# A change to a kernel

A Trainium2 kernel in raw Bass. Each change is traced through the code before it is run; then its result is given, and at the end why.

## The inputs

From the reference program:

~~~python
kernel_name = 'mk_seq_preln_d1_jaxref_r4_0ed402'
~~~

The reference program's inputs, by name, type and shape:

~~~text
L0_attn_x: float32 [4, 1024, 256]
L0_attn_Wq: float32 [256, 256]
L0_attn_bq: float32 [256]
L0_attn_Wk: float32 [256, 256]
L0_attn_bk: float32 [256]
L0_attn_Wv: float32 [256, 256]
L0_attn_bv: float32 [256]
L0_attn_Wo: float32 [256, 256]
L0_attn_bo: float32 [256]
L0_ffn_norm_weight: float32 [256]
L0_ffn_gate_weight: bfloat16 [8, 256]
L0_ffn_gate_bias: bfloat16 [8]
L0_ffn_mlp1_weight: bfloat16 [8, 512, 256]
L0_ffn_mlp1_bias: bfloat16 [8, 512]
L0_ffn_mlp2_weight: bfloat16 [8, 256, 256]
L0_ffn_mlp2_bias: bfloat16 [8, 256]
~~~

## The kernel

This version passes the check below. Parts that the changes do not touch are left out, as marked.

~~~python
from contextlib import ExitStack
import concourse.bass as bass
from concourse import mybir
FP32 = mybir.dt.float32
FP32R = mybir.dt.float32r
BF16 = mybir.dt.bfloat16
INT32 = mybir.dt.int32
ALU = mybir.AluOpType
ACT = mybir.ActivationFunctionType
AX_X = mybir.AxisListType.X
P = 128
B, L, E = 4, 1024, 256
H, HD = 16, 16
NE, TOPK, FI = 8, 2, 256
LIMIT, ALPHA, EPS = 7.0, 1.702, 1e-5
CT = E // P
TT = L // P
HG = 4
NG = H // HG
KT = L // P
STEPS = NG * KT
C = 512
# ... lines 23 to 44 stand in the diff
    EXPERTS = {}
    def place(table, half, *stages):
        table.setdefault(divmod(half, 2), []).extend(stages)
    FIRST = {"stats1": 1, "rstd1": 1, "xn": 4, "x_next": 8, "xT0": 7, "xT1": 8, "qk0": 10, "qk1": 12}
    for table, at in ((AHEAD, AT), (PREP_FIRST, FIRST)):
        for st in ("x_next", "stats1", "rstd1", "xn"):
            place(table, at[st], (st, 0))
        for a in range(2):
            place(table, at[f"xT{a}"], ("xT", a))
    for table, at in ((PREP, {}), (PREP_FIRST, FIRST)):
# ... lines 55 to 61 stand in the diff
        for st in ("gmax", "guard", "flag"):
            place(table, h + AT["length"] + AT[st], (st, 0))
    for st in ("x1_in", "wo_0", "x1_b", "stats2", "rstd2", "xc", "ss", "ms", "rrms", "nf", "nfT", "logits", "gates1", "etop",
               "gates2", "combT"):
        place(POST, AT[st], (st, 0))
    for a in range(2):
# ... lines 68 to 83 stand in the diff
    for l in EXPERTS.values():
        l.sort(key=lambda e: (ORDER.index(e[0]), e[1]))
    LAST_IN, POST_END = {}, {k: [e for e in l if e[0] not in ("x1_in", "x1_b")] for k, l in POST.items()}
    for st, h in (("x1_in", 43), ("x1_b", 55)):
        place(LAST_IN, h, (st, 0))
    HEAD = [("stats1", 0, 0), ("rstd1", 0, 0), ("xn", 0, 0), ("x_in", 0, 1), ("early", 0, 0), ("xT", 0, 0), ("xT", 1, 0)]
    for i in range(4 * NCH + 1):
        tile = [(j % 4, j // 4) for j in (i, i - 1, i - 2)]
        if i < 4 * NCH:
            HEAD += [("qk", *tile[0])]
        if i:
            HEAD += [("part1", *tile[1])]
        if i < 4 * NCH:
            HEAD += [("rope", *tile[0])]
        if i:
            HEAD += [("r1", *tile[1])]
        if i >= 2:
            HEAD += [("length", *tile[2])]
# ... lines 102 to 108 stand in the diff
            HEAD += [("stats1", 0, 1), ("rstd1", 0, 1)]
        if i == 1:
            HEAD += [("xn", 0, 1), ("x_next", 0, 1), ("weights", 0, 0)]
        if i % 4 in (1, 2):
            HEAD += [("v", i % 4 - 1, i // 4)]
        if i == 3:
# ... lines 115 to 121 stand in the diff
        def __init__(self):
            self.n, self.last = 0, None
        def stages(self, b, n, step, place, prep, post, late):
            todo = []
            after, before, before2 = (b + 1, n), ((b, n - 1) if n else (b - 1, NCH - 1)), (b - 1, n)
# ... lines 127 to 154 left out
    with ctx:
        def sb(name, shape, dt):
            return ctx.enter_context(nc.sbuf_tensor(name, shape, dt))
        def ps(name, shape, dt):
            return ctx.enter_context(nc.psum_tensor(name, shape, dt))
        def sem(name):
# ... lines 161 to 169 stand in the diff
        bqk_sb = sb("bqk_sb", [P, 4], FP32)
        wv_sb = sb("wv_sb", [P, CT, E], FP32)
        bv_sb = sb("bv_sb", [P, E], FP32)
        wo_sb = sb("wo_sb", [P, CT, E], FP32)
        bo_sb = sb("bo_sb", [P, E], FP32)
        nw_sb = sb("nw_sb", [P, E], FP32)
# ... lines 176 to 191 left out
        X = sb("X", [P, TC, E], FP32)
        xn = sb("xn", [P, TC, E], FP32)
        xnT = sb("xnT", [P, CT, C], FP32)
# ... lines 195 to 213 stand in the diff
        nf = sb("nf", [P, TC, E], BF16)
        x2b = sb("x2b", [P, TC, E], BF16)
        nfT = sb("nfT", [P, CT, C], BF16)
        acc = sb("acc", [P, TC, E], FP32)
        combT = sb("combT", [2 * NE, C], FP32R)
        W1 = sb("W1", [P, 2, CT, 2 * FI], BF16)
        W2b = sb("W2b", [P, 2, CT * E], BF16)
        W2 = sb("W2", [P, 2, CT * E], FP32R)
# ... lines 222 to 224 left out
        l_sb = sb("l_sb", [P, 2, C], FP32)
        th_sb = sb("th_sb", [P, 2, C], FP32)
        act_sb = sb("act_sb", [P, 2, C], FP32)
# ... lines 228 to 242 left out
        S = ps("S", [P, 2, 2 * C], FP32)
        OP = ps("OP", [P, C], FP32)
        A = ps("A", [P, C], FP32)
        BB = ps("BB", [P, C], FP32)
        D = ps("D", [P, C], FP32)
        c_ld, c_late, c_set, c_set2, passed = (sem(n) for n in ("c_ld", "c_late", "c_set", "c_set2", "passed"))
# ... lines 249 to 259 stand in the diff
        st_ld = [sem("st_ld0"), sem("st_ld1")]
        s_done, exp_done, av_done = sem("s_done"), sem("exp_done"), sem("av_done")
        o_ev, o_w, o_r, sum_r, rec_s, rec_w, rec_r, on_s = (
            sem(n) for n in ("o_ev", "o_w", "o_r", "sum_r", "rec_s", "rec_w", "rec_r", "on_s"))
        x1_ld, x1_b, x1_s, stat2, aggr2, var2_s, rstd2_s, xc_s, ss_s, ms_s, rrms_s, nf_s, nfT_s = (
            sem(n) for n in ("x1_ld", "x1_b", "x1_s", "stat2", "aggr2", "var2_s", "rstd2_s", "xc_s", "ss_s", "ms_s",
                             "rrms_s", "nf_s", "nfT_s"))
        gating, dtop_s, etop_s, comb_s, combT_s, acc_s = (
            sem(n) for n in ("gating", "dtop_s", "etop_s", "comb_s", "combT_s", "acc_s"))
        w1_ld, w2_ld = [sem("w1_ld0"), sem("w1_ld1")], [sem("w2_ld0"), sem("w2_ld1")]
# ... lines 270 to 279 stand in the diff
        out_v = out.rearrange("b (n t p) c -> (b n) p t c", p=P, t=TC)
# ... lines 281 to 292 stand in the diff
                return x2b[:, 0:2, :].rearrange("p t c -> p (t c)")
            return sq[:, :]
        def turned(u, a):
            return g_sb[:, a % 2, :] if in_head(u) else sw[:, a % 2, :]
        def alone(u):
            return not looped(u) and u == B * NCH - 1
# ... lines 299 to 310 left out
        def wait_apart(engine, *waits):
            for signal, value in waits:
                engine.wait_ge(signal, value)
                engine.sem_inc(passed, 1)
# ... lines 315 to 339 left out
        def _(sp):
            loads = (
                (ident[:, :], ident_in), (wqk_sb[:, :, :], wqk.rearrange("(c p) n -> p c n", p=P)), (bqk_sb[:, :], bqk),
                (cos_sb[:, :], rope[0]), (sin_sb[:, :], rope[1]), (same_head_f[:, :], heads_in),
            )
            late = (
                (wv_sb[:, :, :], wv.rearrange("(c p) n -> p c n", p=P)), (bv_sb[:, :], bv[None, :].to_broadcast([P, E])),
                (wo_sb[:, :, :], wo.rearrange("(c p) n -> p c n", p=P)), (bo_sb[:, :], bo[None, :].to_broadcast([P, E])),
                (nw_sb[:, :], nw[None, :].to_broadcast([P, E])),
# ... lines 349 to 370 stand in the diff
                k, bank = filling[0], bank_of(filling)
                u = NCH * bb + n
# ... lines 373 to 392 stand in the diff
                    sp.dma_start(X1s[:, n, :, :], x_v[bass.ds(u, 1)].rearrange("o p t c -> (o p) t c")).then_inc(x1_ld, 16)
                elif st == "final":
                    sp.wait_ge(x2_s, 2 * (u + 1))
                    sp.dma_start(out_v[bass.ds(u, 1)].rearrange("o p t c -> (o p) t c"), acc[:, :, :]).then_inc(out_w, 16)
            def output_way(b, n, g, kt, place):
                u = NCH * b + n
                G = NG * u + g
                if (kt, place) == (0, 1):
                    sp.wait_ge(o_ev, G + 1)
                    sp.dma_start(o_scr[bass.ds(u, 1), g].rearrange("o p t -> (o p) t"), O[:, g % 2, :]).then_inc(o_w, 16)
                if (kt, place) == (1, 1):
                    wait_apart(sp, (o_w, 16 * (G + 1)))
                    for j in range(HG):
                        r = 32 * j + HD
                        sp.dma_start(sums_c[32 * j:32 * (j + 1), :],
                                     o_scr[bass.ds(u, 1), g, r:r + 1, :].rearrange("o h (j t) -> (o h j) t", t=16)).then_inc(sum_r, 16)
# ... lines 409 to 426 left out
            def attend(b, n, s, prep, aside, place=None):
                g, kt = divmod(s, KT)
# ... lines 429 to 438 left out
                if aside is not None and kt == KT - 1:
# ... lines 440 to 443 left out
                    elif prep:
                        wait_apart(sp, (s_done, done), *((scr_w[a], 32 * (b + 2)) for a in range(4)), (flag_s, b + 2))
                        with sp.If(flag_of(b + 1) < 1):
                            stack(b + 1, 0, g - 2, st_ld[g % 2], True)
            def turn(b):
                wait_apart(sp, *((scr_w[a], 32 * (b + 1)) for a in range(4)), (flag_s, b + 1), (m_zero, 16 * B))
                with sp.If(flag_of(b) > 0):
                    if isinstance(b, int) and b == 0:
                        wait_apart(sp, (st_ld[0], STACK), (st_ld[1], STACK))
                    else:
                        wait_apart(sp, (s_done, NCH * PAIRS * b))
                    for n in range(NCH):
                        for g in range(NG):
# ... lines 457 to 464 stand in the diff
                with sp.If(flag_of(b) < 1):
                    for slot in range(2):
                        sp.sem_inc(ex_ld[slot], 4 * EX_STACK)
                    sp.sem_inc(m_w, 16)
# ... lines 469 to 471 left out
            for dst, src in late:
                sp.dma_start(dst, src).then_inc(c_late, 16)
            run(sp, Beside(), stage, attend, lambda: None, turn)
            sp.wait_ge(out_w, 16 * B * NCH)
        @block.tensor
        def _(pe):
            mm = nc.tensor.matmul
# ... lines 479 to 482 left out
            def stage(st, a, bb, n, filling):
# ... lines 484 to 491 left out
                elif st == "xT":
                    pe.wait_ge(xn_s, TC * (u + 1))
                    for t in range(TC):
                        last = nc.tensor.transpose(bank[:, P * t:P * (t + 1)], xn[:, t, P * a:P * (a + 1)], ident[:, :])
                    last.then_inc(d_full, 1)
                elif st == "qk":
                    pe.wait_ge(xnT_s, 2 * (u + 1))
                    for c in range(CT):
                        last = mm(bank[:, :], wqk_sb[:, c, P * a:P * (a + 1)], xnT[:, c, :], start=c == 0, stop=c == CT - 1)
# ... lines 501 to 504 left out
                elif st == "guard" and n == NCH - 1:
                    pe.wait_ge(nsq_s, bb + 1)
                    for t in range(2):
                        last = nc.tensor.transpose(bank[0:1, P * t:P * (t + 1)], nsq2[:, t:t + 1], ident[:, :])
                    last.then_inc(d_full, 1)
                elif st == "v":
                    for t in range(2):
                        for c in range(CT):
                            last = mm(bank[:, E * t:E * (t + 1)], xnT[:, c, P * (2 * a + t):P * (2 * a + t + 1)], wv_sb[:, c, :],
# ... lines 514 to 523 left out
                elif st == "nfT":
# ... lines 525 to 527 left out
                    for c in range(CT):
                        for t in range(TC):
                            last = nc.tensor.transpose(bank[:, :].bitcast(BF16)[:, C * c + P * t:C * c + P * (t + 1)],
                                                       nf[:, t, P * c:P * (c + 1)], identb[:, :])
                    last.then_inc(d_full, 1)
                elif st == "logits":
                    pe.wait_ge(nfT_s, u + 1)
                    for t in range(TC):
                        for c in range(CT):
                            last = mm(bank[:, NE * t:NE * (t + 1)], nfT[:, c, P * t:P * (t + 1)], gate_sb[:, c, :],
                                      start=c == 0, stop=c == CT - 1)
                    last.then_inc(d_full, 1)
                elif st == "combT":
                    pe.wait_ge(comb_s, 4 * (u + 1))
                    for t in range(TC):
                        last = nc.tensor.transpose(bank[0:2 * NE, P * t:P * (t + 1)],
                                                   comb[:, t, :, :].rearrange("p a e -> p (a e)").bitcast(FP32), ident[:, :])
                    last.then_inc(d_full, 1)
                elif st == "b2":
                    pe.wait_ge(combT_s, u + 1)
                    for t in range(2):
                        tok = P * (2 * a + t)
                        last = mm(bank[:, E * t:E * (t + 1)], combT[:, tok:tok + P], b2f[:, :], start=True, stop=True)
# ... lines 551 to 557 left out
            def project_out(a, u, parts_in, bank):
                for t in range(2):
                    tok = P * (2 * a + t)
                    for c in parts_in:
                        last = mm(wo_bank(u, a, bank)[:, t, :], Op[:, c, tok:tok + P], wo_sb[:, c, :],
                                  start=c == 0, stop=c == CT - 1)
                return last
            def expert_up(f, u):
# ... lines 566 to 577 left out
                gate, linear, _ = expert_banks(u, f)
                for gl, bank in ((0, gate), (1, linear)):
# ... lines 580 to 583 left out
                    for c in range(CT):
                        last = mm(bank, W1[:, e % 2, c, FI * gl + P * it:FI * gl + P * (it + 1)], nfT[:, c, :],
                                  start=c == 0, stop=c == CT - 1)
                    last.then_inc(m1_mm, 1)
            def expert_down(m, u):
# ... lines 589 to 592 left out
                if alone(u) and m >= 2:
                    pe.wait_ge(m2_ev, 2 * (NF * u + m - 1))
                bank = expert_banks(u, m)[2]
                for q in range(2):
                    tok = P * (2 * hh + q)
                    if alone(u):
                        for it in range(2):
                            last = mm(bank[:, E * q:E * (q + 1)], hidden_of(u, 2 * e + it)[:, tok:tok + P],
                                      W2[:, e % 2, E * it:E * (it + 1)].bitcast(FP32), start=it == 0, stop=it == 1)
                        continue
                    for k in range(4):
                        it, part = k // 2, (act_hi, act_lo)[k % 2]
                        last = mm(bank[:, E * q:E * (q + 1)], part[:, e % 2, it, tok:tok + P], W2[:, e % 2, E * it:E * (it + 1)],
                                  start=k == 0, stop=k == 3)
                last.then_inc(m2_mm, 1)
            def scores(b, n, s, j2):
                g, kt = divmod(s, KT)
                u = NCH * b + n
                if j2 == 0 and kt == 0:
                    pe.wait_ge(st_ld[g % 2], STACK * (2 * u + g // 2 + 1))
# ... lines 613 to 621 stand in the diff
                u = NCH * b + n
                pe.wait_ge(exp_done, PAIRS * u + 2 * (s + 1))
                if n == 0 and g == 0:
                    pe.wait_ge(v_s, KT * b + kt + 1)
# ... lines 626 to 632 stand in the diff
                if aside is None:
                    return
                after = (b, n, s + 1) if s + 1 < STEPS else (b, n + 1, 0) if n + 1 < NCH else None
                if after:
                    scores(*after, 0)
                aside(0)
                if after:
                    scores(*after, 1)
                values(b, n, s)
                aside(1)
            def turn(b):
                wait_apart(pe, (flag_s, b + 1))
                flag = pe.value_load(exact_flag[0:1, bass.ds(b, 1)], min_val=0, max_val=1)
                with pe.If(flag > 0):
                    if not (isinstance(b, int) and b == 0):
                        wait_apart(pe, (exp_done, NCH * PAIRS * b))
# ... lines 649 to 668 stand in the diff
                    pe.sem_inc(ex_mm, 128)
                    pe.sem_inc(ex_t, 1)
                scores(b, 0, 0, 0)
                scores(b, 0, 0, 1)
            pe.wait_ge(c_ld, 16 * N_LOADS)
            run(pe, Beside(), stage, attend, lambda: None, turn)
        @block.scalar
        def _(act):
            def stage(st, a, bb, n, filling):
                k, bank = filling[0], bank_of(filling)
                u = NCH * bb + n
                if st == "xT" and a == 0:
                    act.wait_ge(d_full, k + 1)
                    nc.scalar.copy(xnT[:, 0, :], bank[:, :]).then_inc(xnT_s, 1)
                elif st == "qk":
                    act.wait_ge(d_full, k + 1)
                    if looped(u) or u or a >= 2:
                        act.wait_ge(qk_sw, 4 * u + a - 1)
                        act.wait_ge(qk_cos, 4 * u + a - 1)
                    nc.scalar.activation(qb[:, a % 2, :], bank[:, :], ACT.Identity, bias=bqk_sb[:, a:a + 1]).then_inc(qk_b, 1)
                elif st == "part1":
                    act.wait_ge(qk_rot, 4 * u + a + 1)
                    if in_head(u):
                        if u:
                            act.wait_ge(scr_w[a], 16 * u)
                    elif a < 2:
                        act.wait_ge(scr_w[a + 2], 16 * u)
                    else:
                        act.wait_ge(scr_w[a - 2], 16 * (u + 1))
                    nc.scalar.copy(parts_of(u, a)[:, 0, :], rot[:, a % 2, :]).then_inc(qk_p1, 1)
                    if in_head(u):
                        if u or a >= 2:
                            act.wait_ge(nrm_red, 4 * u + a - 1)
# ... lines 702 to 710 stand in the diff
                        if t:
                            act.wait_ge(ss_s, TC * u + t)
                        nc.scalar.activation(sqs[:, :], xc[:, n, t, :], ACT.Square, accum_out=ss[:, t:t + 1]).then_inc(ss_s, 1)
                elif st == "nfT":
                    act.wait_ge(d_full, k + 1)
                    nc.scalar.copy(nfT[:, :, :].rearrange("p c t -> p (c t)"), bank[:, :].bitcast(BF16)).then_inc(nfT_s, 1)
# ... lines 717 to 721 left out
                elif st == "up" and alone(u):
                    e, it = divmod(a, 2)
                    act.wait_ge(m1_mm, 2 * (NF * u + a) + 1)
                    act.wait_ge(act_s, NF * u + a - 1)
                    nc.scalar.activation(g_sb[:, a % 2, :], expert_banks(u, a)[0], ACT.Relu, bias=b1r[:, e, it:it + 1],
                                         scale=-1.0).then_inc(g_s, 1)
                    act.wait_ge(g_s, NF * u + a + 1)
# ... lines 729 to 762 left out
            def attend(b, n, s, prep, aside, place=None):
                g, kt = divmod(s, KT)
# ... lines 765 to 771 left out
                after = (b, n, s + 1) if s + 1 < STEPS else (b, n + 1, 0) if n + 1 < NCH else None
# ... lines 773 to 778 left out
            act.wait_ge(c_ld, 16 * N_LOADS)
            for slot in range(2):
                load_expert(slot)
            run(act, Beside(), stage, attend, lambda: None, lambda b: None)
        @block.gpsimd
        def _(pool):
            tt = nc.gpsimd.tensor_tensor
            def stage(st, a, bb, n, filling):
# ... lines 787 to 793 stand in the diff
                    tt(rstd1[:, :], var1[:, :], half_pow[:, :], ALU.pow).then_inc(rstd1_s, 1)
                elif st == "rope":
# ... lines 796 to 802 stand in the diff
                    tt(turned(u, a), turned(u, a), sin_sb[:, cols], ALU.mult).then_inc(qk_sin, 1)
                    if not in_head(u):
# ... lines 805 to 815 stand in the diff
                elif st == "rstd2":
                    pool.wait_ge(var2_s, u + 1)
                    tt(rstd2[:, :], var2[:, :], half_pow[:, :], ALU.pow).then_inc(rstd2_s, 1)
                elif st == "rrms":
                    pool.wait_ge(ms_s, u + 1)
                    tt(rrms[:, :], ms[:, :], half_pow[:, :], ALU.pow).then_inc(rrms_s, 1)
                elif st == "w2":
                    e, it = divmod(a, 2)
                    if it == 0:
                        wait_apart(pool, (w2_ld[e % 2], 16 * (4 * u + e // 2 + 1)))
                        if looped(u) or u or e >= 2:
                            wait_apart(pool, (m2_mm, NF * u + 2 * (e - 1)))
                        nc.gpsimd.tensor_scalar(W2[:, e % 2, :], W2b[:, e % 2, :], 1.0, 1.0, ALU.mult, ALU.mult).then_inc(w2_s, 1)
                elif st == "lo" and not alone(u):
                    e, it = divmod(a, 2)
                    if looped(u) or u or e >= 2:
                        pool.wait_ge(m2_mm, NF * u + 2 * (e - 1))
                    pool.wait_ge(hi_s, NF * u + a + 1)
                    tt(act_lo[:, e % 2, it, :], act_sb[:, a % 2, :], act_hi[:, e % 2, it, :].bitcast(FP32),
                       ALU.subtract).then_inc(lo_s, 1)
            def attend(b, n, s, prep, aside, place=None):
                g, kt = divmod(s, KT)
                if kt == 5 and place in (None, 0) and g % 2 == 0 and s < STEPS \
                        and not (isinstance(b, int) and b == 0 and n == 0 and g == 0):
                    u, c = (NCH * b + n, 0) if g else (NCH * b + n - 1, 1)
                    if b is not B or g == 0:
                        pool.wait_ge(rec_r, 64 * (NG * u + 2 * (c + 1)))
                        pool.wait_ge(o_r, 64 * (NG * u + 2 * (c + 1)))
                        tt(Op[:, c, :], Op[:, c, :], rec_b[:, :], ALU.mult).then_inc(on_s, 1)
# ... lines 845 to 850 stand in the diff
        def _(dve):
            v = nc.vector
            def constants():
                dve.wait_ge(c_late, 16 * N_LATE)
# ... lines 855 to 858 left out
                v.tensor_scalar(b1r[:, :, :], b1_sb[:, :, 0, :], -1.0, LIMIT, ALU.mult, ALU.add).then_inc(c_set2, 1)
# ... lines 860 to 869 left out
            def stage(st, a, bb, n, filling):
                k, bank = filling[0], bank_of(filling)
                u = NCH * bb + n
                if st == "early":
                    v.memset(V[:, :, :, HD:VW], 1.0).then_inc(c_set, 1)
                    dve.wait_ge(c_ld, 16 * N_LOADS)
# ... lines 876 to 879 left out
                elif st == "xn":
                    dve.wait_ge(rstd1_s, u + 1)
                    for t in range(TC):
                        v.tensor_scalar(xn[:, t, :], X[:, t, :], mv1[:, t, 0:1], rstd1[:, t:t + 1],
                                        ALU.subtract, ALU.mult).then_inc(xn_s, 1)
                elif st == "xT" and a == 1:
# ... lines 886 to 907 stand in the diff
                    v.reduce_max(nsq[:, t, 2 * hf + n:2 * hf + n + 1], bank[:, :], AX_X).then_inc(nrm_red, 1)
                elif st == "gmax" and n == NCH - 1:
# ... lines 910 to 914 left out
                elif st == "flag" and n == NCH - 1:
                    dve.wait_ge(nsqa_s, bb + 1)
                    v.tensor_tensor(bound[:, :], nsqa[:, 0:1], nsqa[:, 1:2], ALU.mult).then_inc(bound_s, 1)
# ... lines 918 to 1009 left out
            def expert(st, f, u):
                e, it = divmod(f, 2)
                q, n = f % 2, NF * u + f
                gate, linear, output = expert_banks(u, f)
# ... lines 1014 to 1061 left out
            def attend(b, n, s, prep, aside, place=None):
                g, kt = divmod(s, KT)
# ... lines 1064 to 1076 left out
            def turn(b):
                move_v(b - 1, KT - 1) if looped(b) or b else [move_v(-1, kt) for kt in range(KT)]
                wait_apart(dve, (flag_s, b + 1))
                flag = dve.value_load(exact_flag[0:1, bass.ds(b, 1)], min_val=0, max_val=1)
                with dve.If(flag > 0):
                    for n in range(NCH):
                        with dve.Fori(0, H) as h:
                            for t in range(TC):
                                wait_apart(dve, (ex_mm, 128 * b + 64 * n + t + 1 + TC * h))
                                v.reduce_max(mx[:, TC * n + t, bass.ds(h, 1)], S[:, t % 2, :], AX_X).then_inc(ex_red, 1)
# ... lines 1087 to 1100 stand in the diff
    f = lambda n: np.asarray(d[n])
    wq, wk, wv, wo = (f(f"L0_attn_W{n}") for n in "qkvo")
    by_channel = lambda w: w.reshape(NG, HG, HD, -1).transpose(0, 2, 1, 3).reshape(E, -1)
    wq, wk, bq, bk = (by_channel(w) for w in (wq, wk, f("L0_attn_bq"), f("L0_attn_bk")))
    w1 = f("L0_ffn_mlp1_weight").reshape(NE, CT, P, 2, CT, P)
    w2 = f("L0_ffn_mlp2_weight").reshape(NE, E, CT, P)
    b1 = f("L0_ffn_mlp1_bias").reshape(NE, CT, P, 2)
    return {
        "x": f("L0_attn_x"),
        "wqk": np.concatenate([wk.T, wq.T], axis=1),
        "bqk": np.concatenate([bk, bq]).reshape(4, P).T,
        "wv": wv.T,
        "bv": f("L0_attn_bv"),
        "wo": wo.T,
        "bo": f("L0_attn_bo"),
# ... lines 1116 to 1122 stand in the diff
        "b2": f("L0_ffn_mlp2_bias"),
    }
def constants(np):
    inv = (1.0 / np.float32(10000.0) ** (np.arange(0, HD, 2, dtype=np.float32) / np.float32(HD))).astype(np.float32)
    ang = (np.arange(L, dtype=np.float32)[:, None] * inv[None, :]).astype(np.float32)
    p = np.arange(P)
    channel, head = p % (HG * HD) // HG, p // (HG * HD) * HG + p % HG
# ... lines 1130 to 1151 left out
~~~

## The check

Each version is built for the chip and then run in the instruction-level simulator with its race detector on. The run must end, and the outputs must be finite and agree with the reference within bounds. A version can fail by a data race, a semaphore race, a deadlock, NaN or inf, wrong values, a read of memory that it has not written, or a refusal by the build. The simulator fills memory that was never written with NaN and refuses most reads of bytes that still belong to an earlier tile.

## Change 1, to the kernel above

~~~diff
--- before.py
+++ after.py
@@ -23,22 +23,22 @@
 NCH = L // C
 TC = C // P
 NF = 2 * NE
-SROWS = 6 * HD
-MROWS = 2
+PAIRED = 2 * HD
+HALF = P // 2
+SROWS = 3 * HD
 VW = HD + 1
 SCALE = HD ** -0.5
 SAFE_SCORE = 60.0
-PRODUCTS = ((0, 3), (1, 2), (2, 1))
 def looped(value):
     return not isinstance(value, int)
-def block_kernel(nc, x, wqk, bqk, wv, bv, wo, bo, nw, gate, gate_b, w1, b1, w2, b2, rope, ident_in, heads_in, rank_in, ones_in,
+def block_kernel(nc, x, wqk, bqk, wv, bv, wo, bo, nw, gate, gate_b, w1, b1, w2, b2, rope, ident_in, heads_in, rank_in,
                  out, safe_score=SAFE_SCORE):
     AT = {"stats1": 43, "rstd1": 45, "xn": 49, "x_next": 50, "xT0": 54, "xT1": 55, "qk0": 10, "qk1": 12, "qk2": 22,
-          "qk3": 30, "rope": 2, "part1": 4, "length": 5, "part2": 7, "part3": 10, "v0": 37, "v1": 42, "gmax": 1,
+          "qk3": 30, "rope": 2, "part1": 4, "length": 5, "part2": 5, "v0": 37, "v1": 42, "gmax": 1,
           "guard": 4, "flag": 6, "x1_in": 0, "wo_0": 8, "x1_b": 11, "wo0": 13, "wo1": 14, "stats2": 15, "rstd2": 16, "xc": 17, "ss":
           18, "ms": 18, "rrms": 20, "nf": 22, "nfT": 24, "logits": 26, "gates1": 26, "etop": 27, "gates2": 28,
           "combT": 31, "b20": 32, "b21": 34}
-    FFN0, LAG, PAIRED = 26, 4, True
+    FFN0, LAG = 26, 4
     DOWN, TANH, HIDDEN, UP, HI, LO, W2AT = 0, 2, 2, 1, 4, 6, 3
     PREP, PREP_FIRST, AHEAD = {}, {}, {}
     POST = {}
@@ -55,7 +55,7 @@
         for a in range(4):
             h = at.get(f"qk{a}", AT[f"qk{a}"])
             place(table, h, ("qk", a))
-            for st in ("rope", "part1", "length", "part2", "part3"):
+            for st in ("rope", "part1", "length", "part2"):
                 place(table, h + AT[st], (st, a))
         for a in range(2):
             place(table, AT[f"v{a}"], ("v", a))
@@ -68,16 +68,16 @@
         place(POST, AT[f"wo{a}"], ("wo", a))
         place(POST, AT[f"b2{a}"], ("b2", a))
     for f in range(NF + LAG):
-        h = FFN0 + (f * 3 // 2 * 2 if PAIRED else 3 * f)
+        h = FFN0 + f * 3 // 2 * 2
         if f >= LAG:
             place(EXPERTS, h + DOWN, ("down", f - LAG))
         if f < NF:
             place(EXPERTS, h + UP, ("up", f))
     for f in range(NF):
-        h, after = (FFN0 + (i * 3 // 2 * 2 if PAIRED else 3 * i) for i in (f, f + 1))
+        h, after = (FFN0 + i * 3 // 2 * 2 for i in (f, f + 1))
         for st, off in (("tanh", TANH), ("hidden", HIDDEN), ("hi", HI), ("w2", W2AT), ("lo", LO)):
             place(EXPERTS, (after + off - 2) if off >= 2 else h + off, (st, f))
-    h = FFN0 + ((NF + LAG - 1) * 3 // 2 * 2 if PAIRED else 3 * (NF + LAG - 1)) + 1
+    h = FFN0 + (NF + LAG - 1) * 3 // 2 * 2 + 1
     FINAL = h // 2
     place(EXPERTS, h, ("final", 0))
     ORDER = ("down", "hi", "tanh", "hidden", "w2", "lo", "up", "final")
@@ -102,7 +102,7 @@
         if i == 4 * NCH:
             HEAD += [("length", *tile[1]), ("gmax", 0, 1), ("guard", 0, 1), ("flag", 0, 1)]
         if i >= 2:
-            HEAD += [("part2", *tile[2]), ("part3", *tile[2])]
+            HEAD += [("part2", *tile[2])]
         if i in (6, 8):
             HEAD += [("ahead", i // 2 - 3, 0)]
         if i == 0:
@@ -115,7 +115,7 @@
             HEAD += [("xT", 0, 1), ("xT", 1, 1)]
         if i < 4 * NCH:
             HEAD += [("sum", *tile[0])]
-    HEAD += [("part2", *tile[1]), ("part3", *tile[1])]
+    HEAD += [("part2", *tile[1])]
     HEAD_BANKS = 4
     FILLS = ("xT", "qk", "v", "length", "guard", "wo", "nfT", "logits", "combT", "b2")
     class Beside:
@@ -161,9 +161,9 @@
             return ctx.enter_context(nc.semaphore(name))
         def scratch(name, shape, dt):
             return nc.dram_tensor(name, shape, dt, kind="Internal").ap()
-        q_scr = scratch("q_scr", (B, NCH, 3, E, C), BF16)
-        k_scr = scratch("k_scr", (B, 3, E, L), BF16)
-        m_scr = scratch("m_scr", (B, MROWS, H, L), BF16)
+        q_scr = scratch("q_scr", (B, NCH, 2, E, C), FP32)
+        k_scr = scratch("k_scr", (B, 2, E, L), FP32)
+        m_scr = scratch("m_scr", (B, H, L), FP32)
         o_scr = scratch("o_scr", (B * NCH, NG, P, C), FP32)
         rec_scr = scratch("rec_scr", (B * NCH, NG, HG, C), FP32)
         wqk_sb = sb("wqk_sb", [P, CT, 2 * E], FP32)
@@ -195,19 +195,19 @@
         qb = sb("qb", [P, 2, C], FP32)
         sw = sb("sw", [P, 2, C], FP32)
         rot = sb("rot", [P, 2, C], FP32)
-        parts = sb("parts", [P, 2, 3, C], BF16)
+        parts = sb("parts", [P, 2, 2, C], FP32R)
         sq = sb("sq", [P, C], BF16)
         Vn = sb("Vn", [P, KT, H, HD], FP32)
         V = sb("V", [P, KT, H, VW], FP32)
-        Qs = sb("Qs", [P, 2, HG, C], BF16)
-        Ks = sb("Ks", [P, 2, HG, L], BF16)
+        Qs = sb("Qs", [P, 2, HG // 2, C], FP32R)
+        Ks = sb("Ks", [P, 2, HG // 2, L], FP32R)
         probs = sb("probs", [P, 2, HG * C], FP32)
         O = sb("O", [P, 2, C], FP32)
         Op = sb("Op", [P, CT, C], FP32)
         rec_b = sb("rec_b", [P, C], FP32)
         sums_c = sb("sums_c", [P, 16], FP32)
         rec_c = sb("rec_c", [P, 16], FP32)
-        Mt = sb("Mt", [H, MROWS, L], BF16)
+        Mt = sb("Mt", [H, L], FP32R)
         mx = sb("mx", [P, TT, H], FP32)
         X1s = sb("X1s", [P, 2, TC, E], FP32)
         xc = sb("xc", [P, 2, TC, E], BF16)
@@ -249,11 +249,12 @@
         d_full = sem("d_full")
         x_ld, stat1, aggr1, var1_s, rstd1_s, xn_s, xnT_s = (
             sem(n) for n in ("x_ld", "stat1", "aggr1", "var1_s", "rstd1_s", "xn_s", "xnT_s"))
-        qk_b, qk_sw, qk_cos, qk_sin, qk_rot, qk_p1, qk_sq, qk_r1, qk_p2, qk_p3 = (
-            sem(n) for n in ("qk_b", "qk_sw", "qk_cos", "qk_sin", "qk_rot", "qk_p1", "qk_sq", "qk_r1", "qk_p2", "qk_p3"))
+        qk_b, qk_sw, qk_cos, qk_sin, qk_rot, qk_p1, qk_sq, qk_p2 = (
+            sem(n) for n in ("qk_b", "qk_sw", "qk_cos", "qk_sin", "qk_rot", "qk_p1", "qk_sq", "qk_p2"))
         scr_w = [sem(f"scr_w{a}") for a in range(4)]
         again_ld = sem("again_ld")
         nrm_red, nsq_s, nsqa_s, bound_s, flag_s = (sem(n) for n in ("nrm_red", "nsq_s", "nsqa_s", "bound_s", "flag_s"))
+        ones_s, ones_p = sem("ones_s"), sem("ones_p")
         vn_s, v_s = sem("vn_s"), sem("v_s")
         ex_ld = [sem("ex_ld0"), sem("ex_ld1")]
         ex_mm, ex_red, ex_t, m_set, m_w, m_zero, mt_s = (sem(n) for n in ("ex_mm", "ex_red", "ex_t", "m_set", "m_w", "m_zero", "mt_s"))
@@ -270,10 +271,10 @@
         w2_s, m1_mm, g_s, l_s, th_s, t1_s, act_s, hi_s, lo_s, m2_mm, m2_ev = (
             sem(n) for n in ("w2_s", "m1_mm", "g_s", "l_s", "th_s", "t1_s", "act_s", "hi_s", "lo_s", "m2_mm", "m2_ev"))
         cb_s, fo_s, x2_s, out_w = sem("cb_s"), sem("fo_s"), sem("x2_s"), sem("out_w")
-        N_LOADS, N_LATE = 6, 12
+        N_LOADS, N_LATE = 6, 11
         N_CONST_SET2 = 6
-        STACK = 16 * (2 * len(PRODUCTS) + 1)
-        EX_STACK = 16 * 2 * len(PRODUCTS)
+        EX_STACK = 16 * 8
+        STACK = EX_STACK + 16 * 2
         GATES1, GATING = 13, 18
         PAIRS = 2 * STEPS
         x_v = x.rearrange("b (n t p) c -> (b n) p t c", p=P, t=TC)
@@ -281,12 +282,16 @@
         def bank_of(filling):
             k, _, ahead = filling
             return (D, A, BB, OP)[k % HEAD_BANKS] if ahead else D
+        def rows_of(j, shifts):
+            return slice(HALF * (j // 2), HALF * (j // 2) + SROWS + shifts)
+        def block_of(j):
+            return 2 * (j % 2) + j // 2
         def in_head(u):
             return not looped(u) and u < NCH
         def parts_of(u, a):
             if in_head(u):
-                tile = (l_sb, th_sb, act_sb, acc)[a][:, :, :].bitcast(BF16)
-                return tile.rearrange("p a t -> p (a t)")[:, 0:3 * C].rearrange("p (k t) -> p k t", k=3)
+                tile = (l_sb, th_sb, act_sb, acc)[a][:, :, :].bitcast(FP32R)
+                return tile.rearrange("p a t -> p (a t)").rearrange("p (k t) -> p k t", k=2)
             return parts[:, a % 2, :, :]
         def sq_of(u, a):
             if in_head(u) and a % 2:
@@ -349,22 +354,24 @@
                 (gate_sb[:, :, :], gate.rearrange("(c p) n -> p c n", p=P)),
                 (gate_b_sb[:, :], gate_b[None, :].to_broadcast([P, NE])),
                 (b1_sb[:, :, :, :], b1), (b2_sb[0:NE, :], b2), (b2_sb[NE:2 * NE, :], b2), (rank[:, :], rank_in[None, :].to_broadcast([P, NE])),
-                (Ks[SROWS:SROWS + MROWS, :, :, :].rearrange("p s j t -> p (s j t)"), ones_in),
             )
             assert len(loads) == N_LOADS and len(late) == N_LATE
             def stack(b, n, g, signal, shifts):
-                row, ch = 0, slice(HG * HD * g, HG * HD * (g + 1))
-                for part, blocks in PRODUCTS:
-                    rows = slice(row, row + HD * blocks)
-                    sp.dma_start(Qs[rows, g % 2, :, :].rearrange("p j t -> p (j t)"),
-                                 q_scr[b, n, part, ch, :].rearrange("(d j) t -> d (j t)", j=HG)[:, None, :].to_broadcast([HD, blocks, HG * C])
-                                 ).then_inc(signal, 16)
-                    sp.dma_start(Ks[rows, g % 2, :, :].rearrange("p j t -> p (j t)"),
-                                 k_scr[b, 0:blocks, ch, :].rearrange("a (d j) t -> d a (j t)", j=HG)).then_inc(signal, 16)
-                    row += HD * blocks
+                ch = slice(HG * HD * g, HG * HD * (g + 1))
+                q_of = q_scr[b, n, :, ch, :].rearrange("a (d h j) t -> h a d (j t)", h=2, j=HG // 2)
+                k_of = k_scr[b, :, ch, :].rearrange("a (d h j) t -> h a d (j t)", h=2, j=HG // 2)
+                for h in range(2):
+                    high = slice(HALF * h, HALF * h + PAIRED)
+                    low = slice(HALF * h + PAIRED, HALF * h + SROWS)
+                    qs, ks = (x[:, g % 2, :, :].rearrange("p j t -> p (j t)").bitcast(FP32) for x in (Qs, Ks))
+                    sp.dma_start(qs[high, :], q_of[h, 0][:, None, :].to_broadcast([HD, 2, HG // 2 * C])).then_inc(signal, 16)
+                    sp.dma_start(ks[high, :], k_of[h].rearrange("a d t -> d a t")).then_inc(signal, 16)
+                    sp.dma_start(qs[low, :], q_of[h, 1]).then_inc(signal, 16)
+                    sp.dma_start(ks[low, :], k_of[h, 0]).then_inc(signal, 16)
                 if shifts:
-                    sp.dma_start(Qs[SROWS:SROWS + MROWS, g % 2, :, :],
-                                 m_scr[b, :, HG * g:HG * (g + 1), C * n:C * (n + 1)]).then_inc(signal, 16)
+                    for h in range(2):
+                        sp.dma_start(Qs[HALF * h + SROWS:HALF * h + SROWS + 1, g % 2, :, :].bitcast(FP32),
+                                     m_scr[b, HG * g + 2 * h:HG * g + 2 * h + 2, C * n:C * (n + 1)][None]).then_inc(signal, 16)
             def flag_of(b):
                 return sp.value_load(exact_flag[0:1, bass.ds(b, 1)], min_val=0, max_val=1)
             def stage(st, a, bb, n, filling):
@@ -373,20 +380,20 @@
                 if st == "weights":
                     sp.wait_ge(mt_s, 1)
                     for i in range(B):
-                        sp.dma_start(m_scr[i].rearrange("r h t -> h r t"), Mt[:, :, :]).then_inc(m_zero, 16)
+                        sp.dma_start(m_scr[i], Mt[:, :].bitcast(FP32)).then_inc(m_zero, 16)
                 elif st == "x_in" or st == "x_next" and u + 1 < B * NCH:
                     of = u if st == "x_in" else u + 1
                     if of:
                         sp.wait_ge(xn_s, TC * of)
                     sp.dma_start(X[:, :, :], x_v[bass.ds(of, 1)].rearrange("o p t c -> (o p) t c")).then_inc(x_ld, 16)
                 elif st == "ahead":
-                    wait_apart(sp, (scr_w[0], 32), (scr_w[2], 16), (m_zero, 16 * B), (c_late, 16 * N_LATE))
+                    wait_apart(sp, (scr_w[0], 32), (scr_w[2], 16), (m_zero, 16 * B), (c_late, 16 * N_LATE), (ones_s, 1), (ones_p, 1))
                     stack(0, 0, a, st_ld[a], True)
-                elif st == "part3":
-                    sp.wait_ge(qk_p3, 4 * u + a + 1)
+                elif st == "part2":
+                    sp.wait_ge(qk_p2, 4 * u + a + 1)
                     ch = slice(P * (a % 2), P * (a % 2 + 1))
                     to = k_scr[bb, :, ch, C * n:C * (n + 1)] if a < 2 else q_scr[bb, n, :, ch, :]
-                    sp.dma_start(to.rearrange("a p t -> p a t"), parts_of(u, a)).then_inc(scr_w[a], 16)
+                    sp.dma_start(to.rearrange("a p t -> p a t"), parts_of(u, a).bitcast(FP32)).then_inc(scr_w[a], 16)
                 elif st == "x1_in":
                     if looped(bb) or bb:
                         sp.wait_ge(acc_s, 2 * u)
@@ -457,8 +464,8 @@
                             if g >= 2 or n:
                                 wait_apart(sp, (ex_mm, 128 * b + 16 * (NG * n + g - 1)))
                             stack(b, n, g, ex_ld[g % 2], False)
-                    wait_apart(sp, (m_set, 2 * (b + 1)))
-                    sp.dma_start(m_scr[b].rearrange("r h t -> h r t"), Mt[:, :, :]).then_inc(m_w, 16)
+                    wait_apart(sp, (m_set, b + 1))
+                    sp.dma_start(m_scr[b], Mt[:, :].bitcast(FP32)).then_inc(m_w, 16)
                     wait_apart(sp, (m_w, 16 * (b + 1)))
                     for slot in range(2):
                         stack(b, 0, slot, again_ld if isinstance(b, int) and b == 0 else st_ld[slot], True)
@@ -613,9 +620,9 @@
                 if s or n or looped(b) or b:
                     pe.wait_ge(exp_done, PAIRS * u + 2 * s + j2 - 1)
                 for i in range(2):
-                    j = 2 * j2 + i
-                    last = mm(S[:, j2, C * i:C * (i + 1)], Ks[0:SROWS + MROWS, g % 2, j, P * kt:P * (kt + 1)],
-                              Qs[0:SROWS + MROWS, g % 2, j, :], start=True, stop=True)
+                    rows = rows_of(2 * i + j2, True)
+                    last = mm(S[:, j2, C * i:C * (i + 1)], Ks[rows, g % 2, j2, P * kt:P * (kt + 1)],
+                              Qs[rows, g % 2, j2, :], start=True, stop=True)
                 last.then_inc(s_done, 1)
             def values(b, n, s):
                 g, kt = divmod(s, KT)
@@ -626,7 +633,7 @@
                 if kt == 0 and (g or n or looped(b) or b):
                     pe.wait_ge(o_ev, NG * u + g)
                 for j in range(HG):
-                    last = mm(OP[32 * j:32 * j + VW, :], V[:, kt, HG * g + j, :], probs[:, s % 2, C * j:C * (j + 1)],
+                    last = mm(OP[32 * j:32 * j + VW, :], V[:, kt, HG * g + j, :], probs[:, s % 2, C * block_of(j):C * (block_of(j) + 1)],
                               start=kt == 0, stop=kt == KT - 1)
                 last.then_inc(av_done, 1)
             def attend(b, n, s, prep, aside, place=None):
@@ -649,20 +656,20 @@
                     with pe.Fori(0, NCH * NG // 2) as pair:
                         for slot in range(2):
                             wait_apart(pe, (ex_ld[slot], EX_STACK * (4 * b + 1) + EX_STACK * pair))
-                            with pe.Fori(0, HG) as j:
+                            for j in range(HG):
                                 for t in range(TC):
                                     wait_apart(pe, (ex_red, 128 * b + 16 * slot + t + 1 + 32 * pair + TC * j))
                                     for hf in range(2):
                                         last = mm(S[:, t % 2, C * hf:C * (hf + 1)],
-                                                  Qs[0:SROWS, slot, bass.ds(j, 1), P * t:P * (t + 1)].rearrange("k o t -> k (o t)"),
-                                                  Ks[0:SROWS, slot, bass.ds(j, 1), C * hf:C * (hf + 1)].rearrange("k o t -> k (o t)"),
+                                                  Qs[rows_of(j, False), slot, j % 2, P * t:P * (t + 1)],
+                                                  Ks[rows_of(j, False), slot, j % 2, C * hf:C * (hf + 1)],
                                                   start=True, stop=True)
                                     last.then_inc(ex_mm, 1)
                     wait_apart(pe, (ex_red, 128 * (b + 1) + 1))
                     for t in range(TT):
                         last = nc.tensor.transpose(S[0:H, 0, P * t:P * (t + 1)], mx[:, t, :], ident[:, :])
                     last.then_inc(ex_t, 1)
-                    wait_apart(pe, (m_set, 2 * (b + 1)))
+                    wait_apart(pe, (m_set, b + 1))
                     if isinstance(b, int) and b == 0:
                         wait_apart(pe, (again_ld, 2 * STACK))
                 with pe.If(flag < 1):
@@ -702,9 +709,6 @@
                     else:
                         act.wait_ge(nrm_red, 4 * u + a)
                     nc.scalar.activation(sq_of(u, a), rot[:, a % 2, :], ACT.Square).then_inc(qk_sq, 1)
-                elif st == "part2":
-                    act.wait_ge(qk_r1, 4 * u + a + 1)
-                    nc.scalar.copy(parts_of(u, a)[:, 1, :], sw[:, a % 2, :]).then_inc(qk_p2, 1)
                 elif st == "ss":
                     for t in range(TC):
                         act.wait_ge(xc_s, TC * u + t + 1)
@@ -787,7 +791,7 @@
                 k, bank = filling[0], bank_of(filling)
                 u = NCH * bb + n
                 if st == "early":
-                    nc.gpsimd.memset(Mt[:, :, :], 0.0).then_inc(mt_s, 1)
+                    nc.gpsimd.memset(Mt[:, :].bitcast(FP32), 0.0).then_inc(mt_s, 1)
                     pool.wait_ge(c_ld, 16 * N_LOADS)
                 elif st == "rstd1":
                     pool.wait_ge(var1_s, u + 1)
@@ -796,7 +800,7 @@
                     cols, q = slice(C * n, C * (n + 1)), a % 2
                     if not in_head(u):
                         pool.wait_ge(qk_b, 4 * u + a + 1)
-                        pool.wait_ge(qk_r1, 4 * u + a - 1)
+                        pool.wait_ge(qk_p2, 4 * u + a - 1)
                         pool.wait_ge(qk_sq, 4 * u + a - 1)
                         tt(rot[:, q, :], qb[:, q, :], cos_sb[:, cols], ALU.mult).then_inc(qk_cos, 1)
                     pool.wait_ge(qk_sw, 4 * u + a + 1)
@@ -805,11 +809,9 @@
                         pool.wait_ge(qk_cos, 4 * u + a + 1)
                         pool.wait_ge(qk_sin, 4 * u + a + 1)
                         tt(rot[:, q, :], rot[:, q, :], sw[:, q, :], ALU.add).then_inc(qk_rot, 1)
-                elif st == ("r1" if in_head(u) else "length"):
+                elif st == ("r1" if in_head(u) else "part2"):
                     pool.wait_ge(qk_p1, 4 * u + a + 1)
-                    if in_head(u) and (u or a >= 2):
-                        pool.wait_ge(qk_p3, 4 * u + a - 1)
-                    tt(sw[:, a % 2, :], rot[:, a % 2, :], parts_of(u, a)[:, 0, :], ALU.subtract).then_inc(qk_r1, 1)
+                    tt(parts_of(u, a)[:, 1, :], rot[:, a % 2, :], parts_of(u, a)[:, 0, :].bitcast(FP32), ALU.subtract).then_inc(qk_p2, 1)
                 elif st == "x1_b":
                     wait_apart(pool, (x1_ld, 16 * (u + 1)))
                     tt(X1s[:, n, :, :], X1s[:, n, :, :], bo_sb[:, None, :].to_broadcast([P, TC, E]), ALU.add).then_inc(x1_b, 1)
@@ -845,6 +847,8 @@
                 if aside is not None:
                     aside(0)
                     aside(1)
+            nc.gpsimd.memset(Ks[HALF + PAIRED:P, :, :, :].bitcast(FP32), 1.0).then_inc(ones_p, 1)
+            pool.wait_ge(ones_p, 1)
             pool.wait_ge(c_set, 1)
             run(pool, Beside(), stage, attend, lambda: pool.wait_ge(c_late, 16 * N_LATE), lambda b: None)
         @block.vector
@@ -886,22 +890,19 @@
                     dve.wait_ge(d_full, k + 1)
                     v.tensor_copy(xnT[:, 1, :], bank[:, :]).then_inc(xnT_s, 1)
                 elif st == "rope":
-                    reused = [(qk_rot if in_head(u) else qk_p3, 4 * u + a - 1)] if looped(u) or u or a >= 2 else []
+                    reused = [(qk_rot, 4 * u + a - 1)] if looped(u) or u or a >= 2 else []
                     wait_apart(dve, (qk_b, 4 * u + a + 1), *reused)
                     v.stream_shuffle(turned(u, a), qb[:, a % 2, :], [r ^ HG for r in range(32)]).then_inc(qk_sw, 1)
                     if in_head(u):
                         dve.wait_ge(qk_b, 4 * u + a + 1)
                         if u or a >= 2:
-                            dve.wait_ge(qk_r1, 4 * u + a - 1)
+                            dve.wait_ge(qk_p2, 4 * u + a - 1)
                             dve.wait_ge(qk_sq, 4 * u + a - 1)
                         v.tensor_tensor(rot[:, a % 2, :], qb[:, a % 2, :], cos_sb[:, C * n:C * (n + 1)], ALU.mult).then_inc(qk_cos, 1)
                 elif st == "sum":
                     dve.wait_ge(qk_cos, 4 * u + a + 1)
                     dve.wait_ge(qk_sin, 4 * u + a + 1)
                     v.tensor_tensor(rot[:, a % 2, :], rot[:, a % 2, :], turned(u, a), ALU.add).then_inc(qk_rot, 1)
-                elif st == "part3":
-                    dve.wait_ge(qk_p2, 4 * u + a + 1)
-                    v.tensor_tensor(parts_of(u, a)[:, 2, :], sw[:, a % 2, :], parts_of(u, a)[:, 1, :], ALU.subtract).then_inc(qk_p3, 1)
                 elif st == "length":
                     t, hf = divmod(a, 2)
                     dve.wait_ge(d_full, k + 1)
@@ -1087,14 +1088,13 @@
                     wait_apart(dve, (ex_t, b + 1))
                     if not (isinstance(b, int) and b == 0):
                         wait_apart(dve, (m_w, 16 * b))
-                    v.tensor_scalar(Mt[:, 0, :], S[0:H, 0, :], -1.0, None, ALU.mult).then_inc(m_set, 1)
-                    wait_apart(dve, (m_set, 2 * b + 1))
-                    v.scalar_tensor_tensor(Mt[:, 1, :], S[0:H, 0, :], -1.0, Mt[:, 0, :], ALU.mult, ALU.subtract).then_inc(m_set, 1)
+                    v.tensor_scalar(Mt[:, :], S[0:H, 0, :], -1.0, None, ALU.mult).then_inc(m_set, 1)
                 with dve.If(flag < 1):
-                    dve.sem_inc(m_set, 2)
+                    dve.sem_inc(m_set, 1)
                     dve.sem_inc(ex_red, 128)
             dve.sem_inc(ex_red, 1)
             v.memset(half_pow[:, :], -0.5).then_inc(c_set, 1)
+            v.memset(Ks[PAIRED:HALF, :, :, :].bitcast(FP32), 1.0).then_inc(ones_s, 1)
             v.memset(OP[:, :], 0.0).then_inc(c_set, 1)
             run(dve, Beside(), stage, attend, lambda: None, turn)
 def layouts(np, d):
@@ -1116,7 +1116,6 @@
         "nw": f("L0_ffn_norm_weight"),
         "gate": f("L0_ffn_gate_weight").T,
         "gate_b": f("L0_ffn_gate_bias"),
-        "ones_in": np.ones((MROWS, 2 * HG * L), dtype=f("L0_ffn_gate_weight").dtype),
         "w1": w1.transpose(0, 5, 4, 3, 1, 2).reshape(NE, P, CT, 2 * FI),
         "b1": b1.transpose(2, 0, 3, 1),
         "w2": w2.transpose(0, 3, 2, 1),
~~~

### Trace

1. The hunks, in order.
- Constants: `SROWS` 96 to 48; `PAIRED`=32 and `HALF`=64 are new; `MROWS` and `PRODUCTS` go. `ones_in` leaves the signature and `part3` leaves the schedule; `part2` moves from offset 7 to 5.
- FFN schedule: the true branch of the old `PAIRED` boolean is written out.
- HEAD: the `part3` entries go.
- DRAM: `q_scr`, `k_scr`, `m_scr` become FP32 with 2, 2 and 1 parts.
- SBUF: `parts`, `Qs`, `Ks`, `Mt` become FP32R.
- Semaphores: `qk_r1` and `qk_p3` go; `ones_s` and `ones_p` arrive. `N_LATE` is 11, `EX_STACK` 128, `STACK` 160.
- Helpers: `rows_of` and `block_of` are new; `parts_of` is retyped.
- SP: `late`, `stack`, `weights`, `ahead`, `part2` and `turn` change.
- PE: `scores`, `values` and the exact pass change.
- ACT: `part2` goes. Pool: `Mt` memset, `rope` waits, the subtraction and a `Ks` memset. DVE: `rope` waits, `part3` gone, one-row `Mt`, a `Ks` memset. Layouts: `ones_in` gone.

2. Schedule. `FFN0 + f * 3 // 2 * 2` parses as `FFN0 + (f*3//2*2)`, the old true branch. `(NF + LAG - 1) * 3 // 2 * 2` likewise equals the old value. No change.

3. Space. `parts` goes from 2·3·512·2 = 6144 B to 2·2·512·4 = 8192 B. `Ks` stays at 16384 B, `Qs` at 8192 B, `Mt` at 4096 B. Growth is 2 KiB; the total cannot be formed from the printed lines.

4. Load counts. `late` now holds wv, bv, wo, bo, nw, gate, gate_b, b1, b2, b2, rank: 11, as the assertion asks. `stack` issues 4 DMAs per half, 8 in all, so 128; two shifts add 32, giving 160. PE waits `EX_STACK * (4 * b + 1) + EX_STACK * pair`; each slot takes 4 stacks per b, and the skip path adds `4 * EX_STACK`. `st_ld` waits for multiples of `STACK`, and `again_ld` for `2 * STACK`. All agree.

5. Do the stacked rows match between Q and K? `by_channel` orders channels as (g, d, head). `"a (d h j) t -> h a d (j t)"` with h=2, j=2 gives head = 2h+j. For Q, (j t) has strides C and 1 and merges; for K, strides L and 1 and merges. Q rows in `high`, 32 of them, are row 2d+copy, both copies q_hi. K rows are `"a d t -> d a t"`, row 2d+a, k_hi then k_lo. `low`, rows 32..47, pairs q_lo with k_hi. The sum is hi·hi + hi·lo + lo·hi. For h=1 the rows are 64..95 and 96..111. Destination widths are 1024 for Q and 2048 for K, equal to the sources.

6. Shift row. Qs row 48 (or 112) receives `m_scr[b, HG*g+2h : +2, ...][None]`, shape [1,2,C], heads 2h and 2h+1 in blocks 0 and 1, the same assignment. The K side needs 1.0 at rows 48 and 112. The memsets write 32..63 and 96..127, starting at 32 and 96 with 32 partitions each. The K low DMA later covers 32..47 and 96..111, leaving 48 and 112 at 1.0.

7. Could that DMA race with the memsets? The first writers into `Ks` are the `ahead` stacks, and SP now waits `(ones_s, 1), (ones_p, 1)` before `stack(0, 0, a, ...)`. PE reads after `st_ld`, so it is behind both memsets through SP. Later stacks never write rows 48 or 112. `turn(0)` reaches exact stacks only after `st_ld`. Closed.

8. PE indices. `scores`, j2=0: i=0 takes head 0, rows 0..48, block 0, to S bank (0,0); i=1 takes head 2, rows 64..112, to bank (0,1). j2=1: heads 1 and 3. So head 2i+j2 lies at 512-column block 2·j2+i. `block_of`: 0→0, 1→2, 2→1, 3→3. The same map, given that the exponential keeps the S order, as the old j order required. K and Q both use block j2.

9. Row tiles. The two matmuls of a pair sit in row tiles at 0 and 64, and the Trainium skill says different row tiles must not write one PSUM bank at once. Their outputs are two separate 2 KiB banks, and each bank keeps its row tile in `scores`. In the exact pass j=1 to j=2 changes the row tile on the same S banks. For m = t+4j the wait is `ex_red` at base+m+1, and DVE began with an increment of 1, so all m earlier reductions are done and with them the earlier matmuls. `s_done` is on the second matmul; the skill states that matmuls complete in program order, even across tiles. Closed.

10. Exact path. Static j gives the same waits; `Qs[rows_of(j, False), slot, j % 2, ...]` is [48,128] and Ks is [48,512]. DVE reduces head 4g+j at index h. `m_set` now rises by 1: waits are `b + 1` on SP and PE, and the skip increments 1. No `m_set, 2` remains in the printed lines. `Mt` for b=0 is written after ex_mm, which follows SP's `m_zero` wait.

11. Split. ACT copies rot to the FP32R part 0, rounding; Pool subtracts that part read as FP32 and writes FP32R part 1. Pool touches SBUF only. DMAs bitcast the SBUF side to FP32 and the DRAM scratch is FP32, so no cast is asked of SP. The skill ties casts to the software queue; none occurs here. In the head `parts_of` is 1024 elements of a 1024-element tile: in bounds.

12. Is any buffer reused too early now that `qk_r1` and `qk_p3` are gone? `sw` outside the head: the readers of tile a-2 are Pool's sine product and sum, done at `qk_rot` ≥ 4u+a-1, which DVE waits. At u=2, a=0 this is 7, met by the head. `rot`: after the sum, a tile's readers are part1, the square and the subtraction; the writer waits `qk_p2` and `qk_sq` ≥ 4u+a-1, and p2 follows p1. In the head `g_sb` is released by `qk_rot`. `parts` part 1 is written after `qk_p1`, whose copy waited on `scr_w`.

13. Does the earlier `part2` block anything? Outside the head, rope falls at 12, 14, 24, 32, part1 at 14, 16, 26, 34, Pool and SP part2 at 15, 17, 27, 35. Pool's rope at 24 needs p2 of tile 0 from 15. ACT part1 at 26 needs `scr_w[0]` issued at 15. Nothing points forward. In the head, i=6: r1 of tile 4 ran at i=5, `part2` of tile 4 is listed before `ahead`, so `scr_w[0]` reaches 32. The last `part2` takes tile 7, whose r1 is at i=8. No cycle.

14. Startup. The DVE memset carries its own semaphore, so `c_set` counts are unchanged, and `half_pow` still comes first. The code that binds inputs is left out; `ones_in` is gone from both the signature and the layouts.

15. Weighing. No printed line gives a fault. The riskiest new access is PE's read of Ks rows 48 and 112, filled by two engines' memsets; `(ones_s, 1), (ones_p, 1)` in `ahead` closes it. The remainder is whether the builder takes FP32R operands at partition 64 filled through FP32 views, and the 2 KiB growth. The forecast is a pass.

Verdict before the run: it passes the check (chance of passing: 82 in 100).

### Result

The version passed the check.

## Why change 1 passed

A near version failed with a data race:

~~~text
RaceCondition: Serialization hazard (Pool instruction with Q7 core 0 writing SBUF partitions 96-111 then Pool instruction with Q7 core 6 writing SBUF partitions 96-111): the earlier instruction is Pool instruction #5 and engine Pool is only synchronized with Pool instructions through #4 when the current instruction issues; two Q7 cores both reading, or both writing, the same 16 SBUF partitions at the same time can corrupt data and hang the Pool engine (seen on trn2 hardware). Make the Pool engine wait for the earlier instruction's completion before it issues the current one.
Earlier instruction:
[cut]
~~~

From that version to this one:

~~~diff
--- before.py
+++ after.py
@@ -255,5 +255,5 @@
         again_ld = sem("again_ld")
         nrm_red, nsq_s, nsqa_s, bound_s, flag_s = (sem(n) for n in ("nrm_red", "nsq_s", "nsqa_s", "bound_s", "flag_s"))
-        ones_s = sem("ones_s")
+        ones_s, ones_p = sem("ones_s"), sem("ones_p")
         vn_s, v_s = sem("vn_s"), sem("v_s")
         ex_ld = [sem("ex_ld0"), sem("ex_ld1")]
@@ -388,5 +388,5 @@
                     sp.dma_start(X[:, :, :], x_v[bass.ds(of, 1)].rearrange("o p t c -> (o p) t c")).then_inc(x_ld, 16)
                 elif st == "ahead":
-                    wait_apart(sp, (scr_w[0], 32), (scr_w[2], 16), (m_zero, 16 * B), (c_late, 16 * N_LATE), (ones_s, 2))
+                    wait_apart(sp, (scr_w[0], 32), (scr_w[2], 16), (m_zero, 16 * B), (c_late, 16 * N_LATE), (ones_s, 1), (ones_p, 1))
                     stack(0, 0, a, st_ld[a], True)
                 elif st == "part2":
@@ -848,5 +848,6 @@
                     aside(0)
                     aside(1)
-            nc.gpsimd.memset(Ks[HALF + PAIRED:P, :, :, :].bitcast(FP32), 1.0).then_inc(ones_s, 1)
+            nc.gpsimd.memset(Ks[HALF + PAIRED:P, :, :, :].bitcast(FP32), 1.0).then_inc(ones_p, 1)
+            pool.wait_ge(ones_p, 1)
             pool.wait_ge(c_set, 1)
             run(pool, Beside(), stage, attend, lambda: pool.wait_ge(c_late, 16 * N_LATE), lambda b: None)
~~~

The easiest place to break is Pool's new first instruction, `nc.gpsimd.memset(Ks[HALF + PAIRED:P, ...], 1.0)`. It starts at partition 96, so Q7 core 0 writes partitions 96-111. A later Pool instruction that starts at partition 0 and spans 128 partitions gives 96-111 to core 6. The Trainium skill's GPSIMD page says consecutive Pool instructions are no barrier between cores. The deciding rule comes from the message: two cores must not both write, or both read, the same 16 partitions unless the engine has waited.

The near version signalled the memset on `ones_s`, and only SP waited, with `(ones_s, 2)`. That guards the stacks but not Pool's next instructions. The message shows core 0, then core 6, writing 96-111 with Pool instruction #5 unsynchronized. #5 is likely this memset. The later one is likely the first full-height Pool write, such as `tt(rstd1[:, :], ...)`; the `Mt` memset covers only 16 partitions.

`pool.wait_ge(ones_p, 1)` right after the memset closes it. Its own semaphore lets it wait for 1: DVE also increments `ones_s`, so a Pool wait for 1 there could be met by DVE's memset, and only a wait for 2 would show that Pool's memset is done. SP's `(ones_s, 1), (ones_p, 1)` still puts both fills before the stacks.

The trace in hindsight. The forecast was right. Steps 6 and 7 decided it on the data side: rows 48 and 112 hold 1.0 before the stacks and PE reads. The trace did not close the real risk: it never quoted `pool.wait_ge(ones_p, 1)` and never compared the memset's start at 96 with Pool's later operands that start at 0. Recounted: 11 late loads, 128 and 160 per stack, part2 at 15, 17, 27, 35, `parts` at 8192 B. Steps 3, 8 and 14 rested partly on left-out lines: the space total, the exponential's column order and the input binding. The pass settles the doubts of step 15, the 2 KiB growth and FP32R operands at partition 64, for the build and simulator; a chip was not run.

To carry over. When a Pool instruction is added whose operand starts at a partition other than 0, map its cores from that start and check that there is an explicit drain of Pool or that Pool itself waits for its completion, at a semaphore value that other engines' increments cannot reach without it, before a Pool instruction with another start writes the same 16 partitions that it writes, or reads the same 16 that it reads.
